# A change to a kernel

A Trainium2 kernel in raw Bass. Each change is traced through the code before it is run; then its result is given, and at the end why.

## The inputs

From the reference program:

~~~python
kernel_name = 'mk_xattn_ffn_d2_seqx_r4_4503e3'
~~~

The reference program's inputs, by name, type and shape:

~~~text
x: float32 [2, 512, 512]
ctx_2048: float32 [2, 1024, 512]
L0_ffn_gate_w: float32 [8, 512]
L0_ffn_w1: float32 [8, 512, 1024]
L0_ffn_w2: float32 [8, 1024, 512]
L0_ffn_w3: float32 [8, 512, 1024]
L1_xattn_Wq: float32 [512, 512]
L1_xattn_bq: float32 [512]
L1_xattn_Wkv: float32 [512, 1024]
L1_xattn_bkv: float32 [1024]
L1_xattn_Wp: float32 [512, 512]
L1_xattn_bp: float32 [512]
L1_ffn_w_gate: float32 [2048, 512]
L1_ffn_w_up: float32 [2048, 512]
L1_ffn_w_down: float32 [512, 2048]
L1_ffn_ln_weight: float32 [2048]
~~~

## The kernel

This version passes the check below. Parts that the changes do not touch are left out, as marked.

~~~python
from contextlib import ExitStack
import concourse.bass as bass
from concourse import mybir
F32 = mybir.dt.float32
BF16 = mybir.dt.bfloat16
F16 = mybir.dt.float16
I16 = mybir.dt.int16
I32 = mybir.dt.int32
U8 = mybir.dt.uint8
ALU = mybir.AluOpType
ACT = mybir.ActivationFunctionType
X = mybir.AxisListType.X
BYTES = {F32: 4, I32: 4, BF16: 2, F16: 2, I16: 2, U8: 1}
P = 128
B, SQ, SK, D = 2, 512, 1024, 512
H, HD = 16, 32
T = B * SQ
NT = T // P
NC = B * SK // P
KC = D // P
# ... lines 21 to 25 left out
UNITS = B * H
QT, KT = SQ // P, SK // P
HALF = KT - QT
WID = [SQ if k < HALF else SQ - P * (k - HALF) for k in range(KT)]
OFF = [sum(WID[:k]) for k in range(KT)]
NP = sum(WID)
KBLK, QBLK = 4, 5
# ... lines 33 to 38 stand in the diff
SCALE = float(HD) ** -0.5
LN_EPS, RMS_EPS = 1e-5, 1e-6
CONSTS = 13
V_STEPS = 5
LN_STEPS = 3 * NT + 6
R_ASSIGNED, R_STEPS = 17, 36
F_STEPS_Q = 7 + 2 * NT
# ... lines 46 to 59 stand in the diff
        pe.wait_ge(ready, base + t + 1)
        if t >= 2:
            pe.wait_ge(copied, t - 1)
        for c in range(KC):
            ins = pe.transpose(banks[t % 2][:, c * P:(c + 1) * P], rows[:, t, c * P:(c + 1) * P], ident)
        ins.then_inc(turned, 1)
def program(nc, x, ctx_in, gate_w, w1, w2, w3, Wq, bq, Wkv, bkv, Wp, bp, w_gate, w_up, w_down, ln_w, out, stop=99):
    with ExitStack() as stack:
        def sem(name):
            return stack.enter_context(nc.semaphore(name))
        ARENA = 207 * 1024
        arena = stack.enter_context(nc.sbuf_tensor("arena", [P, ARENA], U8))
        scores = stack.enter_context(nc.psum_tensor("scores", [P, 4 * 512], F32))
        bank4 = stack.enter_context(nc.psum_tensor("bank4", [P, 512], F32))
        bank5 = stack.enter_context(nc.psum_tensor("bank5", [P, 512], F32))
        bank6 = stack.enter_context(nc.psum_tensor("bank6", [P, 512], F32))
        bank7 = stack.enter_context(nc.psum_tensor("bank7", [P, 512], F32))
        class Region:
            def __init__(self, start, end=ARENA):
                self.at, self.end = start, end
            def take(self, dtype, *shape):
                n = BYTES[dtype]
                for s in shape:
                    n *= s
                view = arena[:, self.at:self.at + n].bitcast(dtype)
                self.at += (n + 31) // 32 * 32
                assert self.at <= self.end, "the region is full"
                names = "abcdef"[:len(shape)]
                if len(shape) > 1:
                    sizes = {names[i]: shape[i] for i in range(len(shape))}
                    view = view.rearrange(f"p ({' '.join(names)}) -> p {' '.join(names)}", **sizes)
                return view
# ... lines 92 to 100 left out
        idb = keep.take(BF16, P)
# ... lines 102 to 115 left out
        wkv_loaded = sem("wkv_loaded")
        ctx_loaded = [sem(f"ctx_loaded{a}") for a in range(2)]
        ctx_turned, ctxT_ready = sem("ctx_turned"), sem("ctxT_ready")
        c1_done, cr_done, c2_done, c3_done = (sem(n) for n in ("c1_done", "cr_done", "c2_done", "c3_done"))
        k_proj, v_proj, kf_done, vf_done = (sem(n) for n in ("k_proj", "v_proj", "kf_done", "vf_done"))
# ... lines 121 to 123 left out
        k_turned, kT_ready = sem("k_turned"), sem("kT_ready")
        kst_stored = [sem(f"kst_stored{a}") for a in range(2)]
        ones_set = sem("ones_set")
        v_step, vmax_ready = sem("v_step"), sem("vmax_ready")
        rk = Region(base)
        kvrow = rk.take(BF16, B, H, KT, KROW)
        after_kvrow = rk.at
        wkv = rk.take(F32, KC, 2 * D)
        bkv_row = rk.take(F32, 2 * D)
        cin = [rk.take(F32, D) for _ in range(2)]
        cT = [rk.take(F32, KC, P) for _ in range(2)]
        cr = rk.take(F32, D)
        kf, kx, kr, kd, kqr = (rk.take(F32, H, HD) for _ in range(5))
        kam, ks, kinv = (rk.take(F32, H) for _ in range(3))
        krow = [rk.take(BF16, H, 3, HD) for _ in range(2)]
        kTbuf = [rk.take(BF16, H, P) for _ in range(2)]
        vf = rk.take(F32, NC, D)
        vam = kf.rearrange("p a b -> p (a b)")
# ... lines 142 to 151 stand in the diff
        eP = ra.take(F32, NP)
        p1 = ra.take(F16, NP)
        p2 = ra.take(F16, NP)
        mx = ra.take(F32, QT)
        mr = ra.take(F32, QT)
        mparts = ra.take(BF16, QT, 4)
        osum = ra.take(F32, QT, HD)
        rl = ra.take(F32, QT)
        rm = Region(base)
        wbuf = [(rm.take(F32, 2, KC, EH), rm.take(F32, EC, D)) for _ in range(2)]
        xsin = [rm.take(F32, D) for _ in range(2)]
# ... lines 163 to 228 left out
        def context_parts(u):
            rows = kvrow.rearrange("p b h t c -> p b h (t c)")
            view = rows[:, bass.ds(u // KT, 1), :, bass.ds((u % KT) * KROW, KBLK * HD)]
            return view.rearrange("p b h (c d) -> p (b h) c d", d=HD)
        def by_head(row):
            return row.rearrange("p (h d) -> p h d", h=H)
        def each(col, shape):
            return col.rearrange("p (n o) -> p n o", o=1).broadcast_to([P] + shape)
        x_t = x.rearrange("b (t p) d -> p (b t) d", p=P)
        out_t = out.rearrange("b (t p) d -> p (b t) d", p=P)
# ... lines 239 to 247 stand in the diff
        att_added = sem("att_added")
        gw_loaded, xs_zeroed = sem("gw_loaded"), sem("xs_zeroed")
        zero_made = sem("zero_made")
# ... lines 251 to 261 left out
        y_stored = [sem(f"y_stored{a}") for a in range(2)]
# ... lines 263 to 267 left out
        qst_stored = [sem(f"qst_stored{a}") for a in range(2)]
# ... lines 269 to 282 left out
        f_var, f_std = sem("f_var"), sem("f_std")
        stored = sem("stored")
# ... lines 285 to 294 stand in the diff
                sp.dma_start(cin[a], ctx_t[bass.ds(u, 1)].rearrange("a p d -> p (a d)")).then_inc(ctx_loaded[a], 16)
# ... lines 296 to 301 stand in the diff
                    sp.dma_start(out_t[:, t, :], xres[:, t, :]).then_inc(stored, 16)
                sp.wait_ge(stored, 16 * NT)
# ... lines 304 to 309 left out
            with sp.register("expert") as expert:
                def load_slot(u, a, k, first, last):
                    sp.reg_load(expert, slot_e[0:1, bass.ds(u, 1)])
# ... lines 313 to 322 stand in the diff
                    sp.dma_start(wbuf[a][1], w2[bass.ds(e, 1)].rearrange("e (k p) n -> p (e k) n", p=P)).then_inc(w_loaded[a], 16)
                sweep(sp, SLOTS, load_slot)
# ... lines 325 to 332 left out
            sp.dma_start(bq_row, bq.partition_broadcast(P)).then_inc(wq_loaded, 16)
            sp.dma_start(wp_sb, Wp.rearrange("(k p) n -> p k n", p=P)).then_inc(wp_loaded, 16)
            sp.dma_start(bp_row, bp.partition_broadcast(P)).then_inc(wp_loaded, 16)
            for a in range(2):
# ... lines 337 to 343 stand in the diff
            sweep(sp, H, load_head)
            if stop < 5:
# ... lines 346 to 351 left out
            sp.dma_start(lnw, ln_w.partition_broadcast(P)).then_inc(lnw_loaded, 16)
# ... lines 353 to 363 left out
        def _(pool):
# ... lines 365 to 384 left out
            pool.memset(kvrow[:, :, :, :, KBLK * HD:KROW].rearrange("p b h t c -> p (b h t) c"), 1.0).then_inc(ones_set, 1)
            def store_k(u, a, k, first, last):
                pool.wait_ge(kT_ready, 2 * u + 2)
                pool.dma_start(kst_d[:, :, bass.ds(u * P, P)].rearrange("h r n -> r h n"), kTbuf[a][0:K3]).then_inc(kst_stored[a], 16)
            sweep(pool, NC, store_k)
            pool.wait_ge(v_step, 1)
            pool.partition_all_reduce(svrow, vam, P, bass.bass_isa.ReduceOp.absmax).then_inc(vmax_ready, 1)
            pool.wait_ge(v_step, V_STEPS)
# ... lines 393 to 399 stand in the diff
            pool.memset(zero, 0.0).then_inc(zero_made, 1)
            pool.wait_ge(r_step, R_STEPS)
            pool.wait_ge(xs_zeroed, 16 * SLOTS)
            for t in range(NT):
                for j in range(2):
                    pool.indirect_dma_start(xs_d, bass.IndirectOffsetOnAxis(ap=posi[:, j, t:t + 1], axis=0), xn[:, t, :], None).then_inc(scattered, 16)
            def store_y(u, a, k, first, last):
                pool.wait_ge(y_ready, at(u))
                pool.dma_start(ys_d[bass.ds(u * P, P), :], yb[a]).then_inc(y_stored[a], 16)
            sweep(pool, SLOTS, store_y)
            for a, m in ((0, (SLOTS + 1) // 2), (1, SLOTS // 2)):
                pool.wait_ge(y_stored[a], 16 * m)
            for t in range(NT):
                for j in range(2):
                    pool.indirect_dma_start(grow[2 * t + j], None, ys_d, bass.IndirectOffsetOnAxis(ap=posi[:, j, t:t + 1], axis=0)).then_inc(gathered[t], 16)
            if stop < 3:
                return
            def store_q(u, a, k, first, last):
                pool.wait_ge(qT_ready, 2 * u + 2)
                pool.dma_start(qst_d[:, :, bass.ds(u * P, P)].rearrange("h r n -> r h n"), qTbuf[a][0:K3]).then_inc(qst_stored[a], 16)
            sweep(pool, NT, store_q)
# ... lines 421 to 427 stand in the diff
            if stop < 5:
                return
            for w in range(3):
                pool.wait_ge(fw_sum, w + 1)
                pool.partition_all_reduce(wst[:, 3 + w:4 + w], wst[:, w:w + 1], P, bass.bass_isa.ReduceOp.add).then_inc(fw_all, 1)
        @block.tensor
        def _(pe):
# ... lines 435 to 456 stand in the diff
                else:
                    pe.wait_ge(kf_done, at(u - 1))
                for c in range(KC):
                    ins = pe.matmul(scores[:, 0:D], cT[a][:, c], wkv[:, c, 0:D], start=c == 0, stop=c == KC - 1)
                ins.then_inc(k_proj, 1)
                if not first:
                    pe.wait_ge(vf_done, at(u - 1))
# ... lines 464 to 514 stand in the diff
                else:
                    pe.wait_ge(kT_ready, 2 * NC)
# ... lines 517 to 563 stand in the diff
                smax(0, 0, t)
            turn_m(0, 0)
            sweep(pe, UNITS, att_unit)
# ... lines 567 to 569 left out
            pe.wait_ge(m_ready, UNITS)
            pe.wait_ge(exp_done, UNITS * KT)
            pe.wait_ge(rl_done, UNITS)
            for c in range(KC):
                ins = pe.transpose(bank6[:, c * E:(c + 1) * E], gw[0:E, c * P:(c + 1) * P], idf[0:E, 0:E])
# ... lines 575 to 631 left out
            def turn_q(u, a, first):
# ... lines 633 to 635 left out
                for g, bank in enumerate((bank4, bank5)):
                    view = bank[:].bitcast(BF16)
# ... lines 638 to 660 left out
            def a1_turn(h, a, t, first):
                i = t % 2
                pe.wait_ge(p_ready, 8 * h + t + 1)
                for g, (bank, copied) in enumerate(((bank4, pT_lo), (bank5, pT_hi))):
# ... lines 665 to 668 left out
                    view = bank[:].bitcast(BF16)
                    for c in range(8):
                        ins = pe.transpose(view[:, c * P:(c + 1) * P], p16[i][:, (8 * g + c) * P:(8 * g + c + 1) * P].bitcast(BF16), idb)
                    ins.then_inc(p_turned, 1)
            def a1_pv(h, a, t, first):
                i = t % 2
                bank = (bank6, bank7)[a]
                pe.wait_ge(pT_lo, 8 * h + t + 1)
# ... lines 677 to 683 stand in the diff
                ins.then_inc(av_done, 1)
            def a1_head(h, a, k, first, last):
                for t in range(NT):
                    if t < NT - 2:
                        a1_scores(h, a, t + 2, False)
                    elif not last:
# ... lines 690 to 705 left out
            for t in range(NT):
# ... lines 707 to 712 left out
                bank = (bank4, bank5)[t % 2]
# ... lines 714 to 717 left out
            for t in range(NT):
                pe.wait_ge(oT_ready, at(t))
                bank = (bank6, bank7)[t % 2]
# ... lines 721 to 728 left out
            for w in range(3):
                pe.wait_ge(fw_int, 2 * w + 2)
                rows = wint if w < 2 else wint.rearrange("p (o c) n -> p o (c n)", o=KC)
                for o in range(FC if w < 2 else KC):
                    cols = KC if w < 2 else FC
                    for c0 in range(0, cols, 8 if w == 2 else 4):
                        bank = (bank4, bank5)[g % 2]
# ... lines 736 to 739 left out
                        view = bank[:].bitcast(BF16)
# ... lines 741 to 744 left out
            for t in range(NT):
                pe.wait_ge(f_step, F_STEPS_Q)
                bank = (bank6, bank7)[t % 2]
# ... lines 748 to 751 left out
                view = bank[:].bitcast(BF16)
# ... lines 753 to 768 left out
            for t in range(NT):
                pe.wait_ge(f2_step, 2 * t + 2)
                for g, bank in enumerate((bank4, bank5)):
                    if t:
                        pe.wait_ge(fhT_ready, 2 * (t - 1) + g + 1)
                    view = bank[:].bitcast(BF16)
                    for c in range(8):
                        ins = pe.transpose(view[:, c * P:(c + 1) * P], hqr[:, (8 * g + c) * P:(8 * g + c + 1) * P], idb)
                    ins.then_inc(fh_turned, 1)
                pe.wait_ge(fhT_ready, 2 * t + 2)
                bank = (bank6, bank7)[t % 2]
                if t >= 2:
                    pe.wait_ge(fout_done, t - 1)
                for c in range(FC):
                    ins = pe.matmul(bank[:, :], hqT[:, c], wdT[:, c], start=c == 0, stop=c == FC - 1)
# ... lines 784 to 792 stand in the diff
                parts = context_parts(u)
                act.activation(parts[:, :, 0:3:2], cin[a].rearrange("p (h o d) -> p h o d", h=H, o=1).broadcast_to([P, H, 2, HD]),
# ... lines 795 to 810 stand in the diff
                                   bank[:].bitcast(BF16)[0:K3, :], ACT.Copy).then_inc(kT_ready, 1)
            act.preload_act_table(ACT.Copy)
            sweep(act, NC, kv_tile)
# ... lines 814 to 816 left out
            std(1)
            for b in range(B):
# ... lines 819 to 834 stand in the diff
                    for j in (2 * g, 2 * g + 1):
                        if j == 2 * g and not first:
# ... lines 837 to 856 stand in the diff
                return
            def copy_rows(dst, turned, ready, banks):
                for t in range(NT):
                    act.wait_ge(turned, at(t))
                    act.activation(dst[:, :, t * P:(t + 1) * P], banks[t % 2][:].rearrange("p (c n) -> p c n", c=KC), ACT.Copy).then_inc(ready, 1)
# ... lines 862 to 865 left out
            def slot(u, a, k, first, last):
                for half in range(2):
                    if not first:
                        act.wait_ge(h_done, 2 * (u - 1) + half + 1)
                    act.wait_ge(up_done, 2 * u + half + 1)
# ... lines 871 to 877 stand in the diff
            sweep(act, SLOTS, slot)
            if stop < 3:
                return
# ... lines 881 to 887 stand in the diff
                                   bank[:].bitcast(BF16)[0:K3, :], ACT.Copy).then_inc(qT_ready, 1)
            def exp_tile(h, a, t, first):
# ... lines 890 to 896 stand in the diff
            def a1_head(h, a, k, first, last):
                for t in range(NT):
                    if t < NT - 1:
                        exp_tile(h, a, t + 1, first)
                    elif not last:
                        exp_tile(h + 1, 1 - a, 0, False)
                    act.wait_ge(p_turned, 2 * (8 * h + t) + 2)
                    act.activation(pT[t % 2][:, 8:16].rearrange("p c n -> p (c n)"), bank5[:].bitcast(I16), ACT.Copy).then_inc(pT_hi, 1)
# ... lines 905 to 911 left out
            for w in range(3):
                for o in range(FC if w < 2 else KC):
                    for c0 in range(1 if w < 2 else 2):
                        act.wait_ge(fw_turned, at(g))
                        bank = (bank4, bank5)[g % 2][:].bitcast(BF16)
# ... lines 917 to 939 left out
            for t in range(NT):
                for g, bank in enumerate((bank4, bank5)):
                    act.wait_ge(fh_turned, 2 * t + g + 1)
                    act.activation(hqT[:, 8 * g:8 * g + 8].rearrange("p c n -> p (c n)"), bank[:].bitcast(BF16), ACT.Copy).then_inc(fhT_ready, 1)
        @block.vector
        def _(dve):
            def kv_tile(u, a, k, first, last):
                parts = context_parts(u)
                dve.wait_ge(c1_done, at(u))
                if not first:
                    dve.wait_ge(c3_done, at(u - 1))
                dve.tensor_tensor(by_head(cr), by_head(cin[a]), parts[:, :, 0], ALU.subtract).then_inc(cr_done, 1)
                dve.wait_ge(k_proj, at(u))
# ... lines 953 to 960 stand in the diff
                dve.tensor_scalar(ks, kam, 1.0 / 127.0, 1e-8, ALU.mult, ALU.max).then_inc(ks_done, 1)
                dve.wait_ge(ks_done, at(u))
                dve.reciprocal(kinv, ks).then_inc(kinv_done, 1)
                dve.wait_ge(kinv_done, at(u))
                dve.tensor_tensor(kx, kf, each(kinv, [H, HD]), ALU.mult).then_inc(kx_done, 1)
                dve.wait_ge(kx_done, at(u))
# ... lines 967 to 972 stand in the diff
                dve.wait_ge(kd_done, at(u))
                dve.tensor_tensor(kqr, kd, krow[a][:, :, 0], ALU.subtract).then_inc(kqr_done, 1)
                dve.wait_ge(kq2_done, at(u))
                dve.wait_ge(kqr_done, at(u))
                dve.tensor_tensor(krow[a][:, :, 2], kqr, krow[a][:, :, 1], ALU.subtract).then_inc(krow_ready, 1)
            sweep(dve, NC, kv_tile)
            dve.wait_ge(vf_done, NC)
            dve.tensor_reduce(vam, vf.rearrange("p t d -> p d t"), X, ALU.max, apply_absolute_value=True).then_inc(v_step, 1)
# ... lines 981 to 986 left out
            dve.tensor_tensor(vf, vf, vinv.rearrange("p (o d) -> p o d", o=1).broadcast_to([P, NC, D]), ALU.mult).then_inc(v_step, 1)
            dve.wait_ge(v_step, 4)
            dve.tensor_scalar(vint, vf, MAGIC, MAGIC, ALU.add, ALU.subtract).then_inc(v_step, 1)
# ... lines 990 to 1000 left out
            def layer_norm(j, dst):
# ... lines 1002 to 1015 left out
                for t in range(NT):
                    dve.tensor_scalar(dst[:, t], xres[:, t], ln_t[:, 1, t:t + 1], ln_t[:, 5, t:t + 1], ALU.mult, ALU.add).then_inc(ln_step, 1)
# ... lines 1018 to 1020 left out
            for a in range(2):
                dve.wait_ge(kst_stored[a], 16 * (NC // 2))
            dve.wait_ge(v_step, V_STEPS)
            dve.wait_ge(krow_ready, NC)
            layer_norm(0, xn0)
            for b in range(B):
                s = slice(b * QT, (b + 1) * QT)
                rows = xn0[:, s].rearrange("p t (h d) -> p t h d", h=H)
                rest = qr[:, s].rearrange("p t (h d) -> p t h d", h=H)
# ... lines 1030 to 1051 stand in the diff
                dve.reduce_max(mx[:, t:t + 1], scores[:, s:s + 512 + (t + 1) * P], X).then_inc(max_done, 1)
            def split_m(u, first):
                dve.wait_ge(max_done, QT * u + QT)
                if not first:
                    dve.wait_ge(m_turned, at(u - 1))
                dve.tensor_scalar(mparts[:, :, 0], mx, -1.0, None, ALU.mult).then_inc(m_step, 1)
                dve.wait_ge(m_step, 4 * u + 1)
                dve.scalar_tensor_tensor(mr, mx, -1.0, mparts[:, :, 0], ALU.mult, ALU.subtract).then_inc(m_step, 1)
                dve.wait_ge(m_step, 4 * u + 2)
                dve.tensor_copy(mparts[:, :, 1], mr).then_inc(m_step, 1)
                dve.wait_ge(m_step, 4 * u + 3)
                dve.tensor_tensor(mparts[:, :, 2], mr, mparts[:, :, 1], ALU.subtract).then_inc(m_step, 1)
            def rest_of_p(u, g):
                s, e = OFF[2 * g], OFF[2 * g + 1] + WID[2 * g + 1]
                dve.wait_ge(p1_done, 4 * u + g + 1)
                dve.tensor_tensor(p2[:, s:e], eP[:, s:e], p1[:, s:e], ALU.subtract).then_inc(p2_done, 1)
            def finish_unit(u, first):
                dve.wait_ge(pv_done, at(u))
                if not first:
                    dve.wait_ge(o_done, at(u - 1))
                dve.tensor_reduce(osum, bank7[:, 0:4 * 97].rearrange("p (t c) -> p t c", t=QT)[:, :, 0:K3].rearrange("p t (c d) -> p t d c", d=HD),
                                  X, ALU.add).then_inc(osum_done, 1)
                dve.reciprocal(rl, bank7[:, 96:4 * 97:97]).then_inc(rl_done, 1)
                dve.wait_ge(osum_done, at(u))
                dve.wait_ge(rl_done, at(u))
                dve.tensor_tensor(oatt.rearrange("p b h t d -> p (b h) t d")[:, bass.ds(u, 1)].rearrange("p u t d -> p (u t) d"),
# ... lines 1078 to 1087 stand in the diff
                rest_of_p(u, 1)
                if not last:
                    take_max(u + 1, 0)
# ... lines 1091 to 1103 stand in the diff
            split_m(0, True)
            sweep(dve, UNITS, att_unit)
            dve.wait_ge(o_done, UNITS)
            for t in range(NT):
                dve.tensor_tensor(by_head(xres[:, t]), by_head(xres[:, t]), oatt[:, t // QT, :, t % QT], ALU.add).then_inc(att_added, 1)
# ... lines 1109 to 1115 left out
            dve.tensor_copy(gwT.rearrange("p c e -> p (c e)"), bank6[:, 0:KC * E]).then_inc(gwT_ready, 1)
# ... lines 1117 to 1225 left out
            def finish_head(h, a):
                bank = (bank6, bank7)[a]
# ... lines 1228 to 1360 left out
~~~

## The check

Each version is built for the chip and then run in the instruction-level simulator with its race detector on. The run must end, and the outputs must be finite and agree with the reference within bounds. A version can fail by a data race, a semaphore race, a deadlock, NaN or inf, wrong values, a read of memory that it has not written, or a refusal by the build. The simulator fills memory that was never written with NaN and refuses most reads of bytes that still belong to an earlier tile. The race detector takes semaphore waits and drains, with what follows from them, as order. Queue order serves between TensorE's matmuls and transposes, except in the row-tile case below; on another engine it does not order a compute instruction's write after an earlier compute instruction's read, whatever the distance. It also counts as data races, when nothing orders them, two engines on one PSUM bank and 32-partition quadrant, reads included; two matmuls from different row tiles of one tiling mode into one bank and quadrant; and two Pool instructions in which different Q7 cores both read or both write the same 16 partitions, the cores being counted from each operand's start partition. A wait on an engine's compute instruction covers its earlier compute instructions. Most reads of SBUF or PSUM bytes last written under another tensor's name are refused, padding included.

## Change 1, to the kernel above

~~~diff
--- before.py
+++ after.py
@@ -33,6 +33,7 @@
 KROW = KBLK * HD + 2
 QROW = QBLK * HD
 K3 = 3 * HD
+K2 = 2 * HD
 MAGIC = 12582912.0
 LN255 = 5.541263545158426
 MASKED = -1.0e30
@@ -46,14 +47,17 @@
 FW_GROUPS = 2 * FC + 2 * KC
 def at(u):
     return u + 1
+def past(u, n):
+    return not isinstance(u, int) or u >= n
 def sweep(eng, n, body):
-    body(0, 0, 0, True, n == 1)
-    pairs = (n - 2) // 2
-    if pairs > 0:
-        with eng.Fori(0, pairs) as i:
+    for u in range(2):
+        body(u, u, 0, u == 0, u == n - 1)
+    pairs = max((n - 3) // 2, 0)
+    if pairs:
+        with eng.Fori(1, pairs + 1) as i:
+            body(2 * i, 0, i, False, False)
             body(2 * i + 1, 1, i, False, False)
-            body(2 * i + 2, 0, i + 1, False, False)
-    for u in range(1 + 2 * max(pairs, 0), n):
+    for u in range(2 + 2 * pairs, n):
         body(u, u % 2, u // 2, False, u == n - 1)
 def turn_rows(pe, rows, ready, base, turned, copied, banks, ident):
     for t in range(NT):
@@ -142,10 +146,12 @@
         ra = Region(after_kvrow)
         qrow = ra.take(BF16, B, H, QT, QROW)
         kst = [ra.take(BF16, KT, KROW) for _ in range(2)]
+        vst = [ra.take(BF16, KT, KROW) for _ in range(2)]
         qst = [ra.take(BF16, QT, QROW) for _ in range(2)]
         kA = [ra.take(BF16, SK) for _ in range(2)]
-        kB = [ra.take(BF16, SK) for _ in range(2)]
-        qAB = [ra.take(BF16, 2, SQ) for _ in range(2)]
+        kC = [ra.take(BF16, SK) for _ in range(2)]
+        qA = [ra.take(BF16, SQ) for _ in range(2)]
+        qC = [ra.take(BF16, SQ) for _ in range(2)]
         oatt = ra.take(F32, B, H, QT, HD)
         xn0 = oatt.rearrange("p b h t d -> p (b h t d)").rearrange("p (t d) -> p t d", t=NT)
         qr = Region(ra.at).take(F32, NT, D)
@@ -239,9 +245,10 @@
         ctx_t = ctx_in.rearrange("b (t p) d -> (b t) p d", p=P)
         ln_step, ln_var, ln_std = sem("ln_step"), sem("ln_var"), sem("ln_std")
         qs1, qs_r, qs2, qs3 = (sem(n) for n in ("qs1", "qs_r", "qs2", "qs3"))
-        staged = sem("staged")
-        ka_turned, kb_turned, q_turned, m_turned = (sem(n) for n in ("ka_turned", "kb_turned", "q_turned", "m_turned"))
-        ka_ready, kb_ready, qab_ready, m_ready = (sem(n) for n in ("ka_ready", "kb_ready", "qab_ready", "m_ready"))
+        qrow_ready = sem("qrow_ready")
+        k_staged, v_in, q_staged = ([sem(f"{n}{a}") for a in range(2)] for n in ("k_staged", "v_in", "q_staged"))
+        k0_turned, q_turned, m_turned = (sem(n) for n in ("k0_turned", "q_turned", "m_turned"))
+        ka_ready, kc_ready, q_ready, m_ready = (sem(n) for n in ("ka_ready", "kc_ready", "q_ready", "m_ready"))
         smax_done, max_done, m_step = sem("smax_done"), sem("max_done"), sem("m_step")
         st_done, exp_done, p1_done, p2_done = (sem(n) for n in ("st_done", "exp_done", "p1_done", "p2_done"))
         pv_done, osum_done, rl_done, o_done = (sem(n) for n in ("pv_done", "osum_done", "rl_done", "o_done"))
@@ -285,10 +292,8 @@
         block = stack.enter_context(nc.Block())
         @block.sync
         def _(sp):
-            sp.dma_start(wkv, Wkv.rearrange("(k p) n -> p k n", p=P)).then_inc(wkv_loaded, 16)
-            sp.dma_start(bkv_row, bkv.partition_broadcast(P)).then_inc(wkv_loaded, 16)
             def load_ctx(u, a, k, first, last):
-                if not first:
+                if past(u, 2):
                     sp.wait_ge(ctx_turned, at(u - 2))
                     sp.wait_ge(c1_done, at(u - 2))
                     sp.wait_ge(cr_done, at(u - 2))
@@ -296,6 +301,19 @@
             sweep(sp, NC, load_ctx)
             for b in range(B):
                 sp.dma_start(xres[:, b * QT:(b + 1) * QT, :], x_t[:, b * QT:(b + 1) * QT, :]).then_inc(x_loaded[b], 16)
+            sp.wait_ge(qrow_ready, 1)
+            k_rows = kvrow.rearrange("p b h t c -> p (b h) (t c)")
+            q_rows = qrow.rearrange("p b h t c -> p (b h) (t c)")
+            def stage_unit(u, a, k, first, last):
+                if past(u, 2):
+                    sp.wait_ge(k0_turned, at(u - 2))
+                    sp.wait_ge(q_turned, at(u - 2))
+                sp.dma_start(kst[a].rearrange("p t c -> p (t c)"), k_rows[:, bass.ds(u, 1)].rearrange("p u c -> p (u c)")).then_inc(k_staged[a], 16)
+                sp.dma_start(qst[a].rearrange("p t c -> p (t c)"), q_rows[:, bass.ds(u, 1)].rearrange("p u c -> p (u c)")).then_inc(q_staged[a], 16)
+                if past(u, 2):
+                    sp.wait_ge(pv_done, at(u - 2))
+                sp.dma_start(vst[a].rearrange("p t c -> p (t c)"), k_rows[:, bass.ds(u, 1)].rearrange("p u c -> p (u c)")).then_inc(v_in[a], 16)
+            sweep(sp, UNITS, stage_unit)
             if stop < 2:
                 for t in range(NT):
                     sp.wait_ge(fout_done, at(t))
@@ -313,10 +331,10 @@
                     e = sp.snap(expert)
                     if first:
                         sp.wait_ge(scattered, 16 * 2 * NT)
-                    else:
+                    if past(u, 2):
                         sp.wait_ge(xs_turned, at(u - 2))
                     sp.dma_start(xsin[a], xs_d[bass.ds(u * P, P), :]).then_inc(xs_loaded[a], 16)
-                    if not first:
+                    if past(u, 2):
                         sp.wait_ge(y_done, at(u - 2))
                     sp.dma_start(wbuf[a][0][:, 0], w1[bass.ds(e, 1)].rearrange("e (k p) n -> p (e k) n", p=P)).then_inc(w_loaded[a], 16)
                     sp.dma_start(wbuf[a][0][:, 1], w3[bass.ds(e, 1)].rearrange("e (k p) n -> p (e k) n", p=P)).then_inc(w_loaded[a], 16)
@@ -337,7 +355,7 @@
                 sp.wait_ge(qst_stored[a], 16 * (NT // 2))
                 sp.wait_ge(kst_stored[a], 16 * (NC // 2))
             def load_head(u, a, k, first, last):
-                if not first:
+                if past(u, 2):
                     sp.wait_ge(s_done, 16 * (u - 1))
                 sp.dma_start(khead[a][0:K3, :], kst_d[bass.ds(u, 1)].rearrange("h r n -> r (h n)")).then_inc(k_loaded[a], 16)
                 sp.dma_start(qhead[a][0:K3, :], qst_d[bass.ds(u, 1)].rearrange("h r n -> r (h n)")).then_inc(k_loaded[a], 16)
@@ -393,7 +411,7 @@
             for a in range(2):
                 pool.wait_ge(kst_stored[a], 16 * (NC // 2))
             for a in range(2):
-                pool.memset(kA[a][K3:K3 + 3, :], 1.0).then_inc(ones_set, 1)
+                pool.memset(kC[a][K2:K2 + 3, :], 1.0).then_inc(ones_set, 1)
             if stop < 2:
                 return
             pool.wait_ge(att_added, NT)
@@ -421,7 +439,7 @@
             def stage_v(u, a, k, first, last):
                 if first:
                     pool.wait_ge(moe_added, 2 * NT)
-                else:
+                if past(u, 2):
                     pool.wait_ge(av_done, 8 * (u - 1))
                 pool.tensor_copy(vhead[a], vint[:, :, bass.ds(u * HD, HD)]).then_inc(v_staged, 1)
             sweep(pool, H, stage_v)
@@ -435,22 +453,26 @@
             pe.wait_ge(consts_made, CONSTS)
             def turn_k(u, a):
                 pe.wait_ge(krow_ready, at(u))
-                pe.wait_ge(kT_ready, 2 * u)
+                if past(u, 1):
+                    pe.wait_ge(kT_ready, 2 * u)
                 for g, bank in enumerate((bank4, bank5)):
                     view = bank[:].bitcast(BF16)
                     for h in range(8):
                         ins = pe.transpose(view[0:K3, h * P:(h + 1) * P],
                                            krow[a][:, 8 * g + h].rearrange("p c d -> p (c d)"), idb)
                     ins.then_inc(k_turned, 1)
-            def kv_tile(u, a, k, first, last):
+            def turn_ctx(u, a, k):
                 pe.wait_ge(ctx_loaded[a], 16 * (k + 1))
-                if not first:
+                if past(u, 1):
                     pe.wait_ge(ctxT_ready, at(u - 1))
                 for c in range(KC):
                     ins = pe.transpose(bank6[:, c * P:(c + 1) * P], cin[a][:, c * P:(c + 1) * P], idf)
                 ins.then_inc(ctx_turned, 1)
-                if not first:
-                    turn_k(u - 1, 1 - a)
+            def kv_tile(u, a, k, first, last):
+                if first:
+                    turn_ctx(0, 0, 0)
+                if not last:
+                    turn_ctx(u + 1, 1 - a, k + a)
                 pe.wait_ge(ctxT_ready, at(u))
                 if first:
                     pe.wait_ge(wkv_loaded, 32)
@@ -464,51 +486,51 @@
                 for c in range(KC):
                     ins = pe.matmul(scores[:, D:2 * D], cT[a][:, c], wkv[:, c, D:2 * D], start=c == 0, stop=c == KC - 1)
                 ins.then_inc(v_proj, 1)
+                if not first:
+                    turn_k(u - 1, 1 - a)
                 if last:
                     turn_k(u, a)
             sweep(pe, NC, kv_tile)
-            def prep_turn(what, u, b, first):
+            def turn_keys(u, a, k):
+                pe.wait_ge(k_staged[a], 16 * (k + 1))
+                if past(u, 1):
+                    pe.wait_ge(m_ready, at(u - 1))
+                else:
+                    pe.wait_ge(ctxT_ready, at(NC - 1))
                 view = bank6[:].bitcast(BF16)
-                if what == "ka":
-                    pe.wait_ge(staged, 2 * u + 2)
-                    if first:
-                        pe.wait_ge(ctxT_ready, at(NC - 1))
-                    else:
-                        pe.wait_ge(m_ready, at(u - 1))
-                    for t in range(KT):
-                        ins = pe.transpose(view[0:K3, t * P:(t + 1) * P], kst[b][:, t, 0:K3], idb)
-                    ins.then_inc(ka_turned, 1)
-                elif what == "kb":
-                    pe.wait_ge(ka_ready, at(u))
-                    for t in range(KT):
-                        ins = pe.transpose(view[0:K3, t * P:(t + 1) * P], kst[b][:, t, HD:HD + K3], idb)
-                    ins.then_inc(kb_turned, 1)
-                elif what == "q":
-                    pe.wait_ge(kb_ready, at(u))
-                    for g in range(2):
-                        for t in range(QT):
-                            ins = pe.transpose(view[0:K3, (g * QT + t) * P:(g * QT + t + 1) * P],
-                                               qst[b][:, t, 2 * g * HD:2 * g * HD + K3], idb)
-                    ins.then_inc(q_turned, 1)
+                for t in range(KT):
+                    ins = pe.transpose(view[:, t * P:(t + 1) * P], kst[a][:, t, 0:P], idb)
+                ins.then_inc(k0_turned, 1)
+            def turn_queries(u, a, k):
+                pe.wait_ge(q_staged[a], 16 * (k + 1))
+                pe.wait_ge(ka_ready, at(u))
+                view = bank6[:].bitcast(BF16)
+                for t in range(QT):
+                    pe.transpose(view[:, t * P:(t + 1) * P], qst[a][:, t, HD:HD + P], idb)
+                for t in range(QT):
+                    ins = pe.transpose(view[0:K2, SQ + t * P:SQ + (t + 1) * P], qst[a][:, t, 0:K2], idb)
+                ins.then_inc(q_turned, 1)
             def smax(u, b, t):
                 s = 1024 * (t % 2)
                 if t == 0:
-                    pe.wait_ge(qab_ready, at(u))
-                if not (isinstance(u, int) and u == 0 and t < 2):
+                    pe.wait_ge(q_ready, 2 * u + 1)
+                if past(u, 1) or t >= 2:
                     pe.wait_ge(max_done, QT * u + t - 1)
-                q = qAB[b][0:K3, 0, t * P:(t + 1) * P]
-                pe.matmul(scores[:, s:s + 512], q, kA[b][0:K3, 0:512], start=True, stop=True)
+                q = qA[b][:, t * P:(t + 1) * P]
+                pe.matmul(scores[:, s:s + 512], q, kA[b][:, 0:512], start=True, stop=True)
                 n = (t + 1) * P
-                pe.matmul(scores[:, s + 512:s + 512 + n], q, kA[b][0:K3, 512:512 + n], start=True, stop=False)
+                pe.matmul(scores[:, s + 512:s + 512 + n], q, kA[b][:, 512:512 + n], start=True, stop=False)
                 pe.matmul(scores[:, s + 512 + n - P:s + 512 + n], idb, mask_q, start=False, stop=True).then_inc(smax_done, 1)
             def turn_m(u, b):
                 pe.wait_ge(m_step, 4 * u + 4)
+                pe.wait_ge(q_ready, 2 * u + 2)
                 view = bank6[:].bitcast(BF16)
                 for t in range(QT):
-                    ins = pe.transpose(view[K3:K3 + 3, t * P:(t + 1) * P], mparts[:, t, 0:3], idb)
+                    ins = pe.transpose(view[K2:K2 + 3, t * P:(t + 1) * P], mparts[:, t, 0:3], idb)
                 ins.then_inc(m_turned, 1)
             def st(u, a, k, first):
                 if k == 0:
+                    pe.wait_ge(kc_ready, at(u))
                     pe.wait_ge(m_ready, at(u))
                 if not (first and k < 2):
                     pe.wait_ge(exp_done, KT * u + k - 1)
@@ -517,47 +539,51 @@
                 bank = (bank4, bank5)[k % 2]
                 w = WID[k]
                 diag = k >= HALF
-                pe.matmul(bank[:, 0:w], kA[a][0:K3 + 3, k * P:(k + 1) * P], qAB[a][0:K3 + 3, 0, SQ - w:SQ], start=True, stop=False)
-                ins = pe.matmul(bank[:, 0:w], kB[a][0:K3, k * P:(k + 1) * P], qAB[a][0:K3, 1, SQ - w:SQ], start=False, stop=not diag)
+                pe.matmul(bank[:, 0:w], kA[a][:, k * P:(k + 1) * P], qA[a][:, SQ - w:SQ], start=True, stop=False)
+                ins = pe.matmul(bank[:, 0:w], kC[a][0:K2 + 3, k * P:(k + 1) * P], qC[a][0:K2 + 3, SQ - w:SQ], start=False, stop=not diag)
                 if diag:
                     ins = pe.matmul(bank[:, 0:P], idb, mask_k, start=False, stop=True)
                 ins.then_inc(st_done, 1)
-            def pv(u, a, k, first):
-                if k == 0 and not first:
-                    pe.wait_ge(rl_done, at(u - 1))
+            def pv(u, a, k, r, first):
+                if k == 0:
+                    pe.wait_ge(v_in[a], 16 * (r + 1))
+                    if not first:
+                        pe.wait_ge(rl_done, at(u - 1))
                 if k % 2 == 0:
                     pe.wait_ge(p2_done, 4 * u + k // 2 + 1)
                     pe.wait_ge(p1_done, 4 * u + k // 2 + 1)
                 for t in range(max(0, k - HALF), QT):
                     c = OFF[k] + (t * P - (SQ - WID[k]))
                     for part in (p1, p2):
-                        ins = pe.matmul(bank7[:, t * 97:t * 97 + 97], part[:, c:c + P], kst[a][:, k, HD:HD + 97],
+                        ins = pe.matmul(bank7[:, t * 97:t * 97 + 97], part[:, c:c + P], vst[a][:, k, HD:HD + 97],
                                         start=(k == 0 and t == 0 and part is p1), stop=(k == KT - 1 and t == QT - 1 and part is p2),
                                         skip_group_check=True)
                 if k == KT - 1:
                     ins.then_inc(pv_done, 1)
-            def att_unit(u, a, k, first, last):
+            def att_unit(u, a, r, first, last):
                 b = 1 - a
-                if not last:
-                    prep_turn("ka", u + 1, b, False)
                 st(u, a, 0, first); st(u, a, 1, first)
                 if not last:
-                    prep_turn("kb", u + 1, b, False)
+                    turn_keys(u + 1, b, r + a)
                 st(u, a, 2, first); st(u, a, 3, first)
                 if not last:
-                    prep_turn("q", u + 1, b, False)
+                    turn_queries(u + 1, b, r + a)
                 st(u, a, 4, first); st(u, a, 5, first)
                 if not last:
                     smax(u + 1, b, 0); smax(u + 1, b, 1)
+                pv(u, a, 0, r, first); pv(u, a, 1, r, first)
                 st(u, a, 6, first); st(u, a, 7, first)
                 if not last:
-                    smax(u + 1, b, 2); smax(u + 1, b, 3)
-                for j in range(KT):
-                    pv(u, a, j, first)
+                    smax(u + 1, b, 2)
+                pv(u, a, 2, r, first); pv(u, a, 3, r, first)
+                if not last:
+                    smax(u + 1, b, 3)
+                pv(u, a, 4, r, first); pv(u, a, 5, r, first)
                 if not last:
                     turn_m(u + 1, b)
-            for what in ("ka", "kb", "q"):
-                prep_turn(what, 0, 0, True)
+                pv(u, a, 6, r, first); pv(u, a, 7, r, first)
+            turn_keys(0, 0, 0)
+            turn_queries(0, 0, 0)
             pe.wait_ge(vf_done, NC)
             pe.wait_ge(ones_set, 3)
             for t in range(QT):
@@ -677,7 +703,7 @@
                 pe.wait_ge(pT_hi, 8 * h + t + 1)
                 if t == 0:
                     pe.wait_ge(v_staged, at(h))
-                    if not first:
+                    if past(h, 2):
                         pe.wait_ge(a_post, 3 * (h - 1))
                 for c in range(NC):
                     ins = pe.matmul(bank[:, t * HD:(t + 1) * HD], pT[i][:, c], vhead[a][:, c], start=c == 0, stop=c == NC - 1)
@@ -784,9 +810,18 @@
                 ins.then_inc(fdown_done, 1)
         @block.scalar
         def _(act):
-            def kv_tile(u, a, k, first, last):
+            act.dma_start(wkv, Wkv.rearrange("(k p) n -> p k n", p=P)).then_inc(wkv_loaded, 16)
+            act.dma_start(bkv_row, bkv.partition_broadcast(P)).then_inc(wkv_loaded, 16)
+            def copy_ctx(u, a):
+                if past(u, 2):
+                    act.wait_ge(v_proj, at(u - 2))
                 act.wait_ge(ctx_turned, at(u))
                 act.activation(cT[a].rearrange("p c n -> p (c n)"), bank6[:, :], ACT.Copy).then_inc(ctxT_ready, 1)
+            def kv_tile(u, a, k, first, last):
+                if first:
+                    copy_ctx(0, 0)
+                if not last:
+                    copy_ctx(u + 1, 1 - a)
                 act.wait_ge(ctx_loaded[a], 16 * (k + 1))
                 if first:
                     act.wait_ge(ones_set, 1)
@@ -795,16 +830,17 @@
                                ACT.Copy).then_inc(c1_done, 1)
                 act.wait_ge(cr_done, at(u))
                 act.activation(parts[:, :, 1], by_head(cr), ACT.Copy).then_inc(c2_done, 1)
-                if not first:
-                    copy_kT(u - 1, 1 - a, k - 1 + a)
                 act.wait_ge(kd_done, at(u))
                 act.activation(krow[a][:, :, 0], kd, ACT.Copy).then_inc(kq1_done, 1)
                 act.wait_ge(kqr_done, at(u))
                 act.activation(krow[a][:, :, 1], kqr, ACT.Copy).then_inc(kq2_done, 1)
+                if not first:
+                    copy_kT(u - 1, 1 - a, k - 1 + a)
                 if last:
                     copy_kT(u, a, k)
             def copy_kT(u, a, k):
-                act.wait_ge(kst_stored[a], 16 * k)
+                if past(u, 2):
+                    act.wait_ge(kst_stored[a], 16 * k)
                 for g, bank in enumerate((bank4, bank5)):
                     act.wait_ge(k_turned, 2 * u + g + 1)
                     act.activation(kTbuf[a][0:K3, 8 * g:8 * g + 8].rearrange("p h n -> p (h n)"),
@@ -819,16 +855,16 @@
                 act.wait_ge(ln_step, LN_STEPS - NT + (b + 1) * QT)
                 rows = xn0[:, b * QT:(b + 1) * QT].rearrange("p t (h d) -> p t h d", h=H)
                 parts = qrow[:, b].rearrange("p h t (c d) -> p t h c d", d=HD)
-                for blk in (0, 1, 4):
+                for blk in (2, 3, 4):
                     act.activation(parts[:, :, :, blk], rows, ACT.Copy).then_inc(qs1, 1)
                 act.wait_ge(qs_r, b + 1)
-                act.activation(parts[:, :, :, 2], qr[:, b * QT:(b + 1) * QT].rearrange("p t (h d) -> p t h d", h=H), ACT.Copy).then_inc(qs2, 1)
-            def copy_turned(u, b, turned, dst, ready):
-                act.wait_ge(turned, at(u))
-                act.activation(dst[b][0:K3, :], bank6[:].bitcast(BF16)[0:K3, :], ACT.Copy).then_inc(ready, 1)
+                act.activation(parts[:, :, :, 1], qr[:, b * QT:(b + 1) * QT].rearrange("p t (h d) -> p t h d", h=H), ACT.Copy).then_inc(qs2, 1)
+            def copy_keys(u, b):
+                act.wait_ge(k0_turned, at(u))
+                act.activation(kA[b], bank6[:].bitcast(BF16), ACT.Copy).then_inc(ka_ready, 1)
             def copy_m(u, b):
                 act.wait_ge(m_turned, at(u))
-                act.activation(qAB[b][K3:K3 + 3, 0, :], bank6[:].bitcast(BF16)[K3:K3 + 3, 0:SQ], ACT.Copy).then_inc(m_ready, 1)
+                act.activation(qC[b][K2:K2 + 3, :], bank6[:].bitcast(BF16)[K2:K2 + 3, 0:SQ], ACT.Copy).then_inc(m_ready, 1)
             def att_unit(u, a, k, first, last):
                 b = 1 - a
                 for g in range(4):
@@ -837,20 +873,17 @@
                             act.wait_ge(p2_done, 4 * (u - 1) + g + 1)
                         act.wait_ge(st_done, KT * u + j + 1)
                         act.activation(eP[:, OFF[j]:OFF[j] + WID[j]], (bank4, bank5)[j % 2][:, 0:WID[j]], ACT.Exp, scale=SCALE).then_inc(exp_done, 1)
+                    if g == 0 and not last:
+                        copy_keys(u + 1, b)
                     if g == 0 and not first:
                         act.wait_ge(pv_done, at(u - 1))
                     act.wait_ge(exp_done, KT * u + 2 * g + 2)
                     s, e = OFF[2 * g], OFF[2 * g + 1] + WID[2 * g + 1]
                     act.activation(p1[:, s:e], eP[:, s:e], ACT.Copy).then_inc(p1_done, 1)
-                    if g == 0 and not last:
-                        copy_turned(u + 1, b, ka_turned, kA, ka_ready)
-                    if g == 1 and not last:
-                        copy_turned(u + 1, b, kb_turned, kB, kb_ready)
                 if not last:
                     copy_m(u + 1, b)
             act.preload_act_table(ACT.Exp)
-            copy_turned(0, 0, ka_turned, kA, ka_ready)
-            copy_turned(0, 0, kb_turned, kB, kb_ready)
+            copy_keys(0, 0)
             copy_m(0, 0)
             sweep(act, UNITS, att_unit)
             if stop < 2:
@@ -871,7 +904,8 @@
                     act.activation(sg[:, half * 512:half * 512 + 512], scores[:, half * 512:half * 512 + 512], ACT.Silu).then_inc(silu_done, 1)
                 act.wait_ge(h_turned, 2 * u + 1)
                 act.activation(hT[:, 0:4].rearrange("p c n -> p (c n)"), bank4[:, :], ACT.Copy).then_inc(hT0_ready, 1)
-                act.wait_ge(y_stored[a], 16 * k)
+                if past(u, 2):
+                    act.wait_ge(y_stored[a], 16 * k)
                 act.wait_ge(y_done, at(u))
                 act.activation(yb[a], bank7[:, :], ACT.Copy).then_inc(y_ready, 1)
             act.preload_act_table(ACT.Silu)
@@ -881,7 +915,8 @@
             std(3)
             copy_rows(XT3, x3_turned, x3T_ready, (bank4, bank5))
             for u in range(NT):
-                act.wait_ge(qst_stored[u % 2], 16 * (u // 2))
+                if u >= 2:
+                    act.wait_ge(qst_stored[u % 2], 16 * (u // 2))
                 for g, bank in enumerate((bank4, bank5)):
                     act.wait_ge(q3_turned, 2 * u + g + 1)
                     act.activation(qTbuf[u % 2][0:K3, 8 * g:8 * g + 8].rearrange("p h n -> p (h n)"),
@@ -890,7 +925,7 @@
                 i, n = t % 2, 8 * h + t
                 if not (first and t < 2):
                     act.wait_ge(p_turned, 2 * n - 2)
-                if t == 0 and not first:
+                if t == 0 and past(h, 2):
                     act.wait_ge(a_post, 3 * (h - 1))
                 act.wait_ge(bias_ready, n + 1)
                 act.activation(p16[i], ssb[i], ACT.Exp, bias=ebias[i], scale=-1.0, accum_out=rsum[a][:, t:t + 1]).then_inc(p_ready, 1)
@@ -953,8 +988,6 @@
                 if first:
                     dve.wait_ge(wkv_loaded, 32)
                 dve.tensor_tensor(kf.rearrange("p h d -> p (h d)"), scores[:, 0:D], bkv_row[:, 0:D], ALU.add).then_inc(kf_done, 1)
-                dve.wait_ge(v_proj, at(u))
-                dve.tensor_tensor(vf[:, bass.ds(u, 1)].rearrange("p u d -> p (u d)"), scores[:, D:2 * D], bkv_row[:, D:2 * D], ALU.add).then_inc(vf_done, 1)
                 dve.wait_ge(kf_done, at(u))
                 dve.tensor_reduce(kam, kf, X, ALU.max, apply_absolute_value=True).then_inc(kam_done, 1)
                 dve.wait_ge(kam_done, at(u))
@@ -967,6 +1000,8 @@
                 dve.tensor_scalar(kr, kx, MAGIC, MAGIC, ALU.add, ALU.subtract).then_inc(kr_done, 1)
                 dve.wait_ge(kr_done, at(u))
                 dve.tensor_tensor(kd, kr, each(ks, [H, HD]), ALU.mult).then_inc(kd_done, 1)
+                dve.wait_ge(v_proj, at(u))
+                dve.tensor_tensor(vf[:, bass.ds(u, 1)].rearrange("p u d -> p (u d)"), scores[:, D:2 * D], bkv_row[:, D:2 * D], ALU.add).then_inc(vf_done, 1)
                 dve.wait_ge(c2_done, at(u))
                 dve.tensor_tensor(parts[:, :, 3], by_head(cr), parts[:, :, 1], ALU.subtract).then_inc(c3_done, 1)
                 dve.wait_ge(kq1_done, at(u))
@@ -1030,22 +1065,22 @@
                 parts = qrow[:, b].rearrange("p h t (c d) -> p t h c d", d=HD)
                 dve.wait_ge(qs1, 3 * b + 1)
                 dve.wait_ge(ln_step, LN_STEPS)
-                dve.tensor_tensor(rest, rows, parts[:, :, :, 0], ALU.subtract).then_inc(qs_r, 1)
+                dve.tensor_tensor(rest, rows, parts[:, :, :, 2], ALU.subtract).then_inc(qs_r, 1)
                 dve.wait_ge(qs2, b + 1)
                 dve.wait_ge(qs_r, b + 1)
-                dve.tensor_tensor(parts[:, :, :, 3], rest, parts[:, :, :, 2], ALU.subtract).then_inc(qs3, 1)
+                dve.tensor_tensor(parts[:, :, :, 0], rest, parts[:, :, :, 1], ALU.subtract).then_inc(qs3, 1)
             dve.wait_ge(qs3, B)
             dve.wait_ge(qs1, 3 * B)
             dve.wait_ge(c3_done, NC)
             dve.wait_ge(c2_done, NC)
-            def stage(u, b):
-                dve.tensor_copy(kst[b].rearrange("p t c -> p (t c)"),
-                                kvrow.rearrange("p b h t c -> p (b h) (t c)")[:, bass.ds(u, 1)].rearrange("p u c -> p (u c)")).then_inc(staged, 1)
-                dve.tensor_copy(qst[b].rearrange("p t c -> p (t c)"),
-                                qrow.rearrange("p b h t c -> p (b h) (t c)")[:, bass.ds(u, 1)].rearrange("p u c -> p (u c)")).then_inc(staged, 1)
+            dve.memset(rl, 1.0).then_inc(qrow_ready, 1)
+            def copy_keys(u, b):
+                dve.wait_ge(ka_ready, at(u))
+                dve.tensor_copy(kC[b][0:K2], kA[b][0:K2]).then_inc(kc_ready, 1)
             def copy_q(u, b):
                 dve.wait_ge(q_turned, at(u))
-                dve.tensor_copy(qAB[b][0:K3].rearrange("p g n -> p (g n)"), bank6[:].bitcast(BF16)[0:K3, :]).then_inc(qab_ready, 1)
+                dve.tensor_copy(qA[b], bank6[:].bitcast(BF16)[:, 0:SQ]).then_inc(q_ready, 1)
+                dve.tensor_copy(qC[b][0:K2], bank6[:].bitcast(BF16)[0:K2, SQ:2 * SQ]).then_inc(q_ready, 1)
             def take_max(u, t):
                 s = 1024 * (t % 2)
                 dve.wait_ge(smax_done, QT * u + t + 1)
@@ -1078,10 +1113,10 @@
                                   osum, each(rl, [QT, HD]), ALU.mult).then_inc(o_done, 1)
             def att_unit(u, a, k, first, last):
                 b = 1 - a
+                if not last:
+                    copy_keys(u + 1, b)
                 if not first:
-                    dve.wait_ge(pv_done, at(u - 1))
-                if not last:
-                    stage(u + 1, b)
+                    finish_unit(u - 1, not past(u, 2))
                 rest_of_p(u, 0)
                 if not last:
                     copy_q(u + 1, b)
@@ -1091,13 +1126,14 @@
                 rest_of_p(u, 2)
                 if not last:
                     take_max(u + 1, 1)
+                    take_max(u + 1, 2)
                 rest_of_p(u, 3)
                 if not last:
-                    take_max(u + 1, 2)
                     take_max(u + 1, 3)
                     split_m(u + 1, False)
-                finish_unit(u, first)
-            stage(0, 0)
+                else:
+                    finish_unit(u, False)
+            copy_keys(0, 0)
             copy_q(0, 0)
             for t in range(QT):
                 take_max(0, t)
~~~

### Trace

1. Hunks in order.
- `K2 = 64`; `past`; `sweep` peels u = 0, 1 and loops over pairs.
- Region `ra`: adds `vst`, `kC`, `qA`, `qC`; drops `kB`, `qAB`. New semaphores `qrow_ready`, `k_staged`, `v_in`, `q_staged`, `k0_turned`, `kc_ready`, `q_ready`.
- SP: `wkv` loads move to ACT; `stage_unit` stages `kst`, `qst`, `vst` by DMA; several waits become `past(u, 2)`.
- Pool: ones go to `kC[a][64:67]`.
- PE: `turn_ctx` runs one tile ahead in `bank6`; `turn_k` moves later; `turn_keys`, `turn_queries`; `st`, `pv`, `smax` reordered.
- ACT: `copy_ctx` ahead, `copy_kT` later, `qrow` blocks renumbered, `copy_keys`, `copy_m` into `qC`.
- DVE: `vf` add later, memset of `rl`, `copy_keys`, split `copy_q`, `finish_unit` deferred.

2. `sweep`. n = 16: peel 0, 1; pairs = 6 gives u = 2..13; tail 14, 15. n = 32: pairs = 14 gives 2..29; tail 30, 31. n = 8: 2..5 looped, tail 6, 7. k = u // 2 throughout, and `last` always falls in the tail.

3. `cin[a]` and `cT[a]`. The load of u waits `ctx_turned`, `c1_done`, `cr_done` at u-1, which covers all three readers of tile u-2. `turn_ctx(u+1, 1-a, k+a)`: u = 0 waits `ctx_loaded[1]` ≥ 16, u = 1 waits `ctx_loaded[0]` ≥ 32; both counts are right. `bank6` is rewritten after `ctxT_ready` at(u-1). `cT[a]` is rewritten after `act.wait_ge(v_proj, at(u - 2))`. Can it cycle? ACT tile 1 starts with `copy_ctx(2)`, which needs `turn_ctx(2)` at the head of PE tile 1; that needs `v_proj(0)` issued, `ctxT_ready` ≥ 2 and load 2, whose `c1(0)` and `cr(0)` come from tile 0. No cycle.

4. `krow[a]`. ACT writes it at tile u; its last reader is `turn_k(u-2)`. ACT ran `copy_kT(u-2)` at the end of tile u-1 with `k_turned` ≥ 2(u-2)+2, so the write is ordered. DVE's write of block 2 follows `kq2_done` at(u) from ACT and inherits that order. `turn_k(u-1)` waits `kT_ready` ≥ 2(u-1), raised by `copy_kT(u-2)`. `copy_kT(u-1)` needs `krow_ready` u and `v_proj(u)`, which needs `vf_done(u-1)`; all are reachable. `scores[:, D:2D]` stays guarded by `vf_done` at(u-1).

5. Numerics. `kst` blocks are [c1, c2, c1, c3]. `qrow` blocks become [q3, q2, q1, q1, q1]. `qA` = columns 32..159 = [q2, q1, q1, q1], so `kA·qA` = c1q2 + c2q1 + c1q1 + c3q1. `qC[0:64]` = [q3, q2] and `kC[0:64]` = [c1, c2] give c1q3 + c2q2; rows 64..66 give ones × (−max parts). All six products are present. `qs1` ≥ 3b+1 is now block 2, which `rest` reads. The partition starts at 64 are quadrant aligned.

6. Space. `ra` after `kvrow` (32·8·130·2 = 66560): `qrow` 40960, `kst` and `vst` 8320, `qst` 2560, `kA` and `kC` 8192, `qA` and `qC` 4096, `oatt` 16384, `eP`/`p1`/`p2` with NP = 3328 26624. The growth is only `vst`, 4160 bytes. `base` is left out, so the total cannot be formed.

7. What does the 4160-byte shift overlap? `qr` starts at 80512 past `kvrow` and spans 16384. `rl` sits 26624 + 16 + 16 + 32 + 512 (padded) beyond that start, outside `qr`. In `rk`, `vf` begins near 16384 + 4096 + 4096 + 4096 + 2048 + 10240 + 192 + 6144 + 8192 = 55488 and ends at 88256; `rl` near 107.7 K lies beyond it. `kC` lies at 55936..60032, inside `vf` but on partitions 64..66; Pool's memset follows `pool.wait_ge(v_step, V_STEPS)`, so the last read of `vf` precedes it. The memset of `rl` meets no earlier user in the printed lines.

8. Staging DMAs. `kst`, `vst`, `qst` lie at 40960..51840 over `kqr`, `krow` and `kTbuf`. SP waits `qrow_ready`, raised by DVE after `kst_stored`, `krow_ready` NC, `c2_done`, `c3_done`, `qs3` and `qs1`, so both the old users and the sources are ordered. `kst[a]` is reread only by `turn_keys` (`k0_turned` at(u-2)), `qst[a]` by `turn_queries`, and `vst[a]` by `pv` (`pv_done` at(u-2)). Each semaphore has one DMA in flight. Does SP's wait on `pv_done(u-2)` block `turn_keys(u)`? `kst(u)` is issued before that wait; `kst(u+1)` needs `pv_done(u-2)`, which precedes PE unit u. No cycle.

9. `bank6`. The order is `turn_keys(u)` after `m_ready` u (`copy_m(u-1)`); ACT `copy_keys` after `k0_turned`; `turn_queries` after `ka_ready`; DVE's two copies after `q_turned`; `turn_m` after `q_ready` ≥ 2u+2; `copy_m` after `m_turned`. Every pair of engines is chained.

10. `kA[b]`, `kC[b]`, `qA[b]`, `qC[b]` rewrites for u+1 follow the readers `st(u-1, ·)`. ACT waits `k0_turned`(u+1), a PE instruction after them. DVE inherits that through `ka_ready` and `q_turned`. DVE's read of `kA[b]` in `copy_keys(u-1)` precedes `st(u-1, 0)` through `kc_ready`, and so precedes ACT's next write. `st` sees `qC[0:64]` through `m_ready` ← `m_turned` ← `q_ready` 2u+2.

11. Deadlock in attention. PE `turn_keys(1)` follows `st(0,1)`; ACT's `copy_keys(1)` follows exps 0 and 1, then `p1(0)`. `pv(u,0)` needs `p2` group 0 and `rl_done` u; DVE runs `finish_unit(u-1)` before `rest_of_p(u,0)`, needing `pv_done(u-1)` from PE. `smax(u+1,2)` needs `take_max(u+1,0)`, after `rest_of_p(u,1)`, reachable. DVE's `take_max(u+1,2)` needs `smax(u+1,2)`, issued after `st(u,7)`, which needs `exp_done` 8u+6; reachable. `smax(u+1,3)` needs max 1. `turn_m` needs `split_m`, after `rest_of_p(u,3)`, which needs exps 6, 7. No cycle.

12. `p2` and `p1` rewrites follow `pv_done`(u-1): in `finish_unit(u-1)` on DVE and at g = 0 on ACT. In `bank7`, does `pv(u,0)` overtake the `osum` reduce? `rl_done` comes from the later DVE instruction and covers it.

13. `rl`. The memset is new, and the next access is `reciprocal(rl, …)` in `finish_unit(0)`. The chain memset → `qrow_ready` → SP DMA → `k_staged` → PE → `pv_done` → DVE wait orders them. For u = 1, `finish_unit(0, True)` skips `o_done`; u = 2 calls `finish_unit(1, False)` and waits `o_done` ≥ 1. At u = 31, `finish_unit(31, False)` waits `o_done` ≥ 31. Counts hold.

14. `oatt` aliases `xn0`, `eP` aliases `qr`; their first writes follow `qrow_ready`. `mx` rewrite by `take_max(u+1,0)` against the `split_m(u)` reads: DVE waited `m_step` 4u+2 and up. `mparts` keeps `m_turned`. Interleaved `smax` and `st` groups use other banks than `bank7`, so `pv`'s accumulation bits survive. The matmul with 67 rows from partition 0 follows one with 128 rows into the same bank; both start at row 0, so no second row tile is involved.

15. Relaxed waits. At u = 1 the dropped waits were for value 0 (`at(-1)`, `16*0`, `3*0`) and ordered nothing.

16. Weighing. No fault follows from the printed lines. The riskiest new access is the DMA into `vst[a]` over the previous `pv` reads, closed by `sp.wait_ge(pv_done, at(u - 2))`. The residual risks are the unformed space total and the left-out lines. The forecast is a pass.

Verdict before the run: it passes the check (chance of passing: 66 in 100).

### Result

The version passed the check.

## Why change 1 passed

A near version failed with a data race:

~~~text
PsumBankConflict: PSUM bank conflict (core 0): Activation READ(bank6) and the earlier DVE READ(bank6) both use PSUM bank 6, partitions 0-31, and nothing orders them: the earlier instruction is DVE instruction #234 and engine Activation is only synchronized with DVE instructions through #233.
Prior Instruction I-7260 : DVE TensorCopy wait:S[k0_turned]>=1 out=[dt.bfloat16@arena_set+79984:[[105984, 64], [1, 1024]]] in=[dt.bfloat16@bank6_set:[[1024, 64], [1, 1024]]]  update:S[kc_ready]++1
[cut]
~~~

From that version to this one:

~~~diff
--- before.py
+++ after.py
@@ -505,5 +505,4 @@
                 pe.wait_ge(q_staged[a], 16 * (k + 1))
                 pe.wait_ge(ka_ready, at(u))
-                pe.wait_ge(kc_ready, at(u))
                 view = bank6[:].bitcast(BF16)
                 for t in range(QT):
@@ -532,4 +531,5 @@
             def st(u, a, k, first):
                 if k == 0:
+                    pe.wait_ge(kc_ready, at(u))
                     pe.wait_ge(m_ready, at(u))
                 if not (first and k < 2):
@@ -1076,6 +1076,6 @@
             dve.memset(rl, 1.0).then_inc(qrow_ready, 1)
             def copy_keys(u, b):
-                dve.wait_ge(k0_turned, at(u))
-                dve.tensor_copy(kC[b][0:K2], bank6[:].bitcast(BF16)[0:K2, :]).then_inc(kc_ready, 1)
+                dve.wait_ge(ka_ready, at(u))
+                dve.tensor_copy(kC[b][0:K2], kA[b][0:K2]).then_inc(kc_ready, 1)
             def copy_q(u, b):
                 dve.wait_ge(q_turned, at(u))
~~~

The tightest place is `bank6` after `turn_keys`, where both `kA` and `kC` need the transposed keys. The Trainium skill's page "PSUM — Partial Sum Buffer" gives the rule: two engines on one bank and quadrant collide, two readers included, with status 1004 and mostly wrong data. The message agrees.

The near version broke that rule. Its DVE copy read `bank6[:].bitcast(BF16)[0:K2, :]` after `dve.wait_ge(k0_turned, at(u))`. This is I-7260: it waits on `k0_turned`, covers 64 partitions and updates `kc_ready`. The ACT side is cut from the message. It is likely ACT's `copy_keys`, which waits on `k0_turned` alone, so nothing ordered the two reads.

This version leaves ACT as the only reader of the keys in `bank6`. DVE runs `dve.tensor_copy(kC[b][0:K2], kA[b][0:K2])` from SBUF after `dve.wait_ge(ka_ready, at(u))`. `turn_queries` therefore needs only `ka_ready` before it overwrites the bank.

The wait `pe.wait_ge(kc_ready, at(u))` moves to `st`. There it orders the matmul's read of `kC` after DVE's write. Through `k0_turned` of unit u+2 it also orders ACT's next write of that `kA[b]` after DVE's read. This version on a chip: not run.

The trace in hindsight. Steps 9 and 10 decided it, though step 16 ranked `vst[a]` as riskiest rather than `bank6`.

Step 8 is false in "over `kqr`, `krow` and `kTbuf`". `kqr` spans 38912..40960, so the range 40960..51840 covers `kam`, `ks`, `kinv`, `krow` and part of `kTbuf`. The ordering through `qrow_ready` still holds.

Step 7 is false in "16 + 16 + 32 + 512 (padded)". `take` pads `mx` and `mr` to 32 bytes each, so `rl` starts 26624 + 32 + 32 + 32 + 512 past 80512, at 107744. It still lies outside `qr` and beyond `vf`.

Step 6 left space open because `base` is left out, and the build settles that it fits. If I-7260's 79984 is `kC[0]` in bf16 elements (likely), `base` is 159968 − 66560 − 55936 = 37472. `ra` then ends at 211808 of 211968, a margin of 160 bytes. The pass also clears the left-out lines, for the simulator only.

To carry over. When a change gives one PSUM result two consumers on different engines, check whether both wait only on the producer's semaphore; two reads of one bank and quadrant need an order between them. Where one consumer reads the other's SBUF copy instead, check what orders that read before the copy's next rewrite.
